# A change to a kernel

A Trainium2 kernel in raw Bass. Each change is traced through the code before it is run; then its result is given, and at the end why.

## The inputs

The reference program's inputs, by name, type and shape:

~~~text
x: float32 [10000, 512]
src: int32 [10000]
dst: int32 [10000]
L0_gnn_W1: float32 [512, 1024]
L0_gnn_a_src1: float32 [4, 256]
L0_gnn_a_dst1: float32 [4, 256]
L0_gnn_b1: float32 [1024]
L0_gnn_W2: float32 [1024, 1024]
L0_gnn_a_src2: float32 [4, 256]
L0_gnn_a_dst2: float32 [4, 256]
L0_gnn_b2: float32 [1024]
L0_gnn_Wfc: float32 [1024, 512]
L0_gnn_bfc: float32 [512]
L0_ffn_Wg: float32 [512, 8]
L0_ffn_W1: float32 [8, 512, 64]
L0_ffn_b1: float32 [8, 64]
L0_ffn_W2: float32 [8, 64, 512]
L0_ffn_b2: float32 [8, 512]
~~~

## The kernel

This version passes the check below. Parts that the changes do not touch are left out, as marked.

~~~python
from contextlib import ExitStack
import concourse.bass as bass
from concourse import mybir
F32 = mybir.dt.float32
F32R = mybir.dt.float32r
BF16 = mybir.dt.bfloat16
I32 = mybir.dt.int32
ALU = mybir.AluOpType
ACT = mybir.ActivationFunctionType
AX = mybir.AxisListType
ds = bass.ds
P = 128
EPS = 1e-5
SLOPE = 0.2
BIG = 1e30
HEADS = 4
# ... lines 17 to 31 left out
        self.q, self.b, self.h, self.phase = q, b, h, phase
        self.Q, self.T = q + pairs * phase, 2 * q + tiles * phase
# ... lines 34 to 42 left out
class Space:
    def __init__(self, nc, start):
        self.nc, self.start, self.end = nc, start, (start + 31) // 32 * 32
    def take(self, name, shape, dt=F32):
        tensor = self.nc.alloc_sbuf_tensor_at(name, shape, dt, offset=self.end)
        size = 2 if dt == BF16 else 4
        for n in shape[1:]:
            size *= n
        self.end += (size + 31) // 32 * 32
        return tensor
    def pair(self, name, shape):
        return [self.take(f"{name}_{part}", shape, F32R) for part in ("hi", "lo")]
def wait(eng, sem, value):
    if not isinstance(value, int) or value > 0:
        eng.wait_ge(sem, value)
def early(eng, value):
    return value if isinstance(value, int) else eng.snap(eng.to_reg(value))
def gnn_ffn_kernel(nc, x, src, dst, w1, as1, ad1, b1, w2, as2, ad2, b2, wfc, bfc, wg, f1, fb1, f2, fb2, out):
    N, D = x.shape
    E = src.shape[0]
    HC = w1.shape[1]
# ... lines 64 to 67 left out
    PAIRS = -(-TILES // 2)
# ... lines 69 to 83 left out
    assert E < OVMUL and COLS * OVMUL < 1 << 24
# ... lines 85 to 90 stand in the diff
        def sem(name):
            return ctx.enter_context(nc.semaphore(name))
        banks01 = ctx.enter_context(nc.psum_tensor("banks01", [P, 2, 512], F32))
        bank2 = ctx.enter_context(nc.psum_tensor("bank2", [P, 512], F32))
        banks34 = ctx.enter_context(nc.psum_tensor("banks34", [P, 2, 512], F32))
        bank5 = ctx.enter_context(nc.psum_tensor("bank5", [P, 512], F32))
        banks67 = ctx.enter_context(nc.psum_tensor("banks67", [P, 2, 512], F32))
        bank = [banks01[:, 0, :], banks01[:, 1, :], bank2[:, :], banks34[:, 0, :], banks34[:, 1, :], bank5[:, :],
                banks67[:, 0, :], banks67[:, 1, :]]
        base = Space(nc, nc.sbuf_base)
        ident = base.take("ident", [P, P])
        iota_pair = base.take("iota_pair", [P, 2 * P])
# ... lines 103 to 109 stand in the diff
        absent = base.take("absent", [P, PAIRS, 2, 2])
        ov_start = base.take("ov_start", [1, PAIRS + 8], I32)
        gidx = base.take("gidx", [P, 4], I32)
        small_f = [base.take(f"small_f{b}", [P, 128]) for b in range(2)]
        stat_c = base.take("stat_c", [P, 2, 12])
        gate_f = base.take("gate_f", [P, 2, 16])
        weights_b = Space(nc, base.end)
        w2_hi = weights_b.take("w2_hi", [P, KH, ROW], F32R)
        w2_raw = Space(nc, weights_b.end).take("w2_raw", [P, KH, ROW])
        w2_lo = weights_b.take("w2_lo", [P, KH, ROW], F32R)
        weights_c = Space(nc, base.end)
# ... lines 121 to 123 left out
        assert weights_c.end <= weights_b.end
        agg = Space(nc, weights_b.end)
        GS = agg.pair("GS", [P, HC])
        mixed = [agg.take(f"mixed{u}", [P, HC]) for u in range(2)]
# ... lines 128 to 133 stand in the diff
        OH = [agg.take(f"OH{b}", [P, 2 * P], F32R) for b in range(2)]
        NM = agg.take("NM", [P, 2 * P])
        ohT = agg.take("ohT", [P, 2, P])
        only_b = Space(nc, agg.end)
        wfc_raw = only_b.take("wfc_raw", [P, KH, D])
        feed_raw = Space(nc, only_b.end)
        f1_raw = feed_raw.take("f1_raw", [P, KD, 2, FG])
        f2_raw = feed_raw.take("f2_raw", [P, KF, D])
        biases = only_b.end
        b1_bc = only_b.take("b1_bc", [P, HC])
# ... lines 144 to 180 left out
        earlier = placement.take("earlier", [P, BLK, BLK], BF16)
# ... lines 182 to 224 left out
        small = [Small(f) for f in small_f]
# ... lines 226 to 232 left out
        consts, edges_in, bias_in = sem("consts"), sem("edges_in"), sem("bias_in")
# ... lines 234 to 240 left out
        f_raw_in, wfc_in, wc_hi_done, wc_lo_done, fb2_sum, c_const = (sem(n) for n in (
            "f_raw_in", "wfc_in", "wc_hi_done", "wc_lo_done", "fb2_sum", "c_const"))
# ... lines 243 to 248 left out
        stored1 = [sem(f"stored1_{u}") for u in range(2)]
# ... lines 250 to 259 stand in the diff
         so_agg, so_den, so_sum, mo_staged, so_staged) = (sem(n) for n in (
# ... lines 261 to 266 left out
        (fc_done, x2_done, c_stats, c_root, xn_done, c_xT, xT2_hi, xT2_lo, f1_done, c_top, c_squash, c_prob, ffn_in,
         gelu_done, gsum_done, c_gT, gT_hi, gT_lo, f2_done, out_sum) = (sem(n) for n in (
             "fc_done", "x2_done", "c_stats", "c_root", "xn_done", "c_xT", "xT2_hi", "xT2_lo", "f1_done", "c_top",
             "c_squash", "c_prob", "ffn_in", "gelu_done", "gsum_done", "c_gT", "gT_hi", "gT_lo", "f2_done", "out_sum"))
        def pair_of(q, phase):
            return Pair(q, q % 2, q // 2, phase, PAIRS, TILES) if 0 <= q < PAIRS else None
# ... lines 273 to 283 left out
        def g1_count(s):
            return 16 * (s.h + 1 + HALFP * s.phase)
        def g0_count(s):
            return 32 * (s.h + 1) + s.phase * (32 * HALFP - 16 * s.b) - (16 if s.last else 0)
        def alone(eng, *waits):
            waits = [(sem_, early(eng, value)) for sem_, value in waits]
            if not all(isinstance(value, int) for _, value in waits):
                eng.wait_ge(consts, 1)
            for sem_, value in waits:
                wait(eng, sem_, value)
# ... lines 294 to 308 left out
        with nc.Block() as block:
            @block.sync
            def _(sp):
# ... lines 312 to 321 left out
                def others_load(j):
                    wait(sp, alike_found, j - 1)
                    sp.dma_start(others[j % 2][0:EROWS, :, :].rearrange("p r c -> p (r c)"),
                                 dst[j * PROWS * EC:(j + 1) * PROWS * EC].partition_broadcast(EROWS)).then_inc(others_in[j % 2], 16)
# ... lines 326 to 577 left out
            def _(pe):
# ... lines 579 to 661 left out
                pe.transpose(bank[4][:, 0:2 * KH], a_row[:, :], ident[0:2 * KH, 0:2 * KH]).then_inc(a_turned, 1)
# ... lines 663 to 667 left out
                for t in range(1, TILES):
# ... lines 669 to 671 left out
                        turn(t + 1)
# ... lines 673 to 688 stand in the diff
                    for u in range(2):
                        ins = pe.transpose(ohT_ps[:, u, :], OH[s.b][:, u * P:(u + 1) * P].bitcast(F32), ident[:, :])
                    ins.then_inc(onehotT, 1)
                def target_values(s):
                    pe.wait_ge(onehotT_copied, s.Q + 1)
                    pe.wait_ge(ad_ready, s.Q + 1)
                    pe.wait_ge(soft, 8 * s.Q + 5)
                    for u in range(2):
                        ins = pe.matmul(edge_ps, ohT[:, u, :], small[s.b].rhs8[:, u, :], start=(u == 0), stop=(u == 1))
                    ins.then_inc(edge_rhs, 1)
                def sum_weights(s):
                    pe.wait_ge(edge_weight, s.Q + 1)
# ... lines 701 to 704 left out
                def aggregate(s, u, banks=3):
                    pe.wait_ge(scaled_lo, 4 * s.Q + 4)
# ... lines 707 to 721 left out
                def dense(s, u, ks):
                    for k in ks:
                        if k % 4 == 0:
                            pe.wait_ge(relu_hi, 2 * (s.T + u) + 1 + k // 4)
                            pe.wait_ge(relu_lo, 2 * (s.T + u) + 1 + k // 4)
                        if 0 < k < KH - 1:
                            three([bank[5 + i][:, 0:W3] for i in range(3)], hT[u], (w2_hi, w2_lo), k, KH - 1, thirds)
                            continue
                        for i in range(3):
                            if k == 0:
                                wait(pe, h2_done, 3 * (s.T + u - 1) + i + 1)
                            ins = three([bank[5 + i][:, 0:W3]], hT[u], (w2_hi, w2_lo), k, KH - 1, [thirds[i]])
                            if k == KH - 1:
                                ins.then_inc(dense_done, 1)
# ... lines 736 to 743 left out
                def overflow_sum(s):
                    with Over(pe, s, total) as (g, k):
                        other = OH[1 - s.b]
                        pe.wait_ge(so_match, k + 1)
                        pe.wait_ge(norm, s.Q * 4 + 2)
# ... lines 749 to 762 left out
                        for u in s.us:
                            for i, part in enumerate(GS):
                                for half in range(2):
                                    ins = pe.matmul(bank[(3, 6)[u] + half], other[:, u * P:(u + 1) * P],
# ... lines 767 to 769 left out
                pe.wait_ge(ov_ready, 1)
# ... lines 771 to 782 stand in the diff
                        aggregate(s, u, (3, 6)[u])
                    overflow_sum(s)
                def sequential_b(s):
# ... lines 786 to 790 left out
                        turn_mixed(s, u)
# ... lines 792 to 818 stand in the diff
                        dense(s, 0, (6, 7))
                        if n:
                            sum_weights(n)
                        if 1 in s.us:
                            dense(s, 1, (0, 1, 2))
                        if n:
                            aggregate(n, 0)
                        if 1 in s.us:
# ... lines 827 to 832 stand in the diff
                    fast_b()
# ... lines 834 to 841 stand in the diff
                            wait(pe, x2_done, s.t(u))
                        if k % 4 == 0:
                            pe.wait_ge(relu_hi, 2 * (s.T + u) + 1 + k // 4)
                            pe.wait_ge(relu_lo, 2 * (s.T + u) + 1 + k // 4)
# ... lines 846 to 854 stand in the diff
                        ins = pe.transpose(bank[u][:, k * P:(k + 1) * P], xn2[:, u, k * P:(k + 1) * P], ident[:, :])
                    ins.then_inc(c_xT, 1)
                def feed_in(s, u, finished, turned=1):
# ... lines 858 to 862 left out
                    for k in range(KD):
                        for i, (l, r) in enumerate(((hi, f1_hi), (hi, f1_lo), (lo, f1_hi))):
                            for j in range(2):
# ... lines 866 to 874 stand in the diff
                def feed_out(s, u, read):
                    wait(pe, ffn_in, 2 * read)
                    pe.wait_ge(gT_hi, s.t(u) + 1)
                    pe.wait_ge(gT_lo, s.t(u) + 1)
                    for k in range(KF):
                        ins = three([bank[6 + u]], gT[u], (f2_hi, f2_lo), k, KF - 1, [(0, D)])
                    ins.then_inc(f2_done, 1)
                def sequential_c(s):
# ... lines 883 to 887 left out
                        turn_mixed(s, u)
# ... lines 889 to 911 stand in the diff
                            aggregate(s, 1)
                        if n:
                            target_values(n)
                        if q == 1:
                            pe.wait_ge(wc_hi_done, 3)
                            pe.wait_ge(wc_lo_done, 3)
# ... lines 918 to 924 stand in the diff
                            turn_mixed(s, 1)
# ... lines 926 to 934 left out
                            feed_in(p, 1, p.t(0))
# ... lines 936 to 942 stand in the diff
                            turn_mixed(n, 0)
# ... lines 944 to 950 stand in the diff
                    pe.wait_ge(wc_hi_done, 3)
                    pe.wait_ge(wc_lo_done, 3)
                    pe.wait_ge(c_const, 1)
                    over_pairs(pe, 1, sequential_c)
            @block.vector
            def _(v):
# ... lines 957 to 983 left out
                def place_find(j):
# ... lines 985 to 989 left out
                    v.tensor_tensor((alike if j else alike_any)[0:R, :, :], others[j % 2][0:R, :, :],
                                    dst_i[0:R, :].unsqueeze(1).to_broadcast(full), ALU.is_equal).then_inc(alike_found, 1)
# ... lines 992 to 1278 left out
                v.tensor_scalar(absent[:, :, :, 1], slot_loc[:, 0:MAIN].rearrange("p (q j) -> p q j", j=3)[:, :, 0:2],
                                0.0, -BIG, ALU.is_lt, ALU.mult).then_inc(meta_ready, 1)
                v.wait_ge(meta_ready, 3)
                v.wait_ge(ov_ready, 1)
                v.wait_ge(cleared, 1)
                total = overflow_total(v)
                def al_src(row):
                    return row[:, HC:HC + HEADS]
                def match(s):
# ... lines 1288 to 1299 stand in the diff
                    gone = (absent[:, s.q, :, :] if isinstance(s.q, int) else
                            absent[:, :, :, :].rearrange("p q u s -> p (q u s)")[:, ds(s.q * 4, 4)].rearrange("p (u s) -> p u s", u=2))
                    ad = H[:, :, 0, HC + HEADS:ROW]
                    v.wait_ge(h_in[s.b], h_count(s))
                    v.wait_ge(g0_in[s.b], g0_count(s))
                    v.tensor_tensor(m.X, H[:, :, :, HC:HC + HEADS], gone.unsqueeze(3).to_broadcast(four),
                                    ALU.add).then_inc(soft, 1)
                    v.wait_ge(soft, n + 1)
                    v.tensor_tensor(m.lsum, m.X[:, :, 0, :], m.X[:, :, 1, :], ALU.max).then_inc(soft, 1)
                    v.wait_ge(soft, n + 2)
                    v.wait_ge(edge_max, s.Q + 1)
                    v.tensor_tensor(m.lsum, m.lsum, m.amax, ALU.max).then_inc(soft, 1)
                    v.wait_ge(soft, n + 3)
                    v.tensor_tensor(m.lsum, m.lsum, ad, ALU.add).then_inc(soft, 1)
                    v.wait_ge(soft, n + 4)
                    shift = m.rhs8[:, :, HEADS:2 * HEADS]
                    v.scalar_tensor_tensor(shift, m.lsum, SLOPE, m.lsum, ALU.mult, ALU.max).then_inc(soft, 1)
                    v.tensor_tensor(m.X, m.X, ad.unsqueeze(2).to_broadcast(four), ALU.add).then_inc(soft, 1)
                    v.wait_ge(soft, n + 6)
                    v.scalar_tensor_tensor(m.X, m.X, SLOPE, m.X, ALU.mult, ALU.max).then_inc(soft, 1)
                    v.wait_ge(soft, n + 7)
                    v.tensor_tensor(m.X, m.X, shift.unsqueeze(2).to_broadcast(four), ALU.subtract).then_inc(soft, 1)
                def logits(z, row, sem_, n):
                    v.tensor_tensor(z, al_src(row), edge_ps[:, 0:HEADS], ALU.add).then_inc(sem_, 1)
# ... lines 1324 to 1326 left out
                    v.tensor_tensor(z, z, edge_ps[:, HEADS:2 * HEADS], ALU.subtract).then_inc(sem_, 1)
                    v.wait_ge(sem_, n + 3)
                    v.tensor_scalar(z, z, 0.0, None, ALU.min).then_inc(sem_, 1)
                def edge_logits(s):
                    v.wait_ge(g1_in[s.b], g1_count(s))
                    v.wait_ge(edge_rhs, s.Q + 1)
                    logits(small[s.b].z, G1[s.b], zed, 4 * s.Q)
                def scale_low(s):
                    for h in range(HEADS):
                        cols = slice(h * C, (h + 1) * C)
                        v.wait_ge(scaled_hi, 4 * s.Q + h + 1)
                        v.scalar_tensor_tensor(GS[1][:, cols], G1[s.b][:, cols], small[s.b].w1[:, h:h + 1],
                                               GS[0][:, cols].bitcast(F32), ALU.mult, ALU.subtract).then_inc(scaled_lo, 1)
                def sums(s):
                    m = small[s.b]
                    v.wait_ge(x_weight, s.Q + 1)
                    v.tensor_tensor(m.den, m.W[:, :, 0, :], m.W[:, :, 1, :], ALU.add).then_inc(norm, 1)
                    v.wait_ge(norm, 4 * s.Q + 1)
                    v.wait_ge(den_done, s.Q + 1)
                    v.tensor_tensor(m.den, m.den, den_ps, ALU.add).then_inc(norm, 1)
                def shares(s):
                    m = small[s.b]
                    v.wait_ge(norm, 4 * s.Q + 2)
                    v.reciprocal(m.rden, m.den).then_inc(norm, 1)
                    v.wait_ge(norm, 4 * s.Q + 3)
                    v.tensor_tensor(m.Wn, m.W, m.rden.unsqueeze(2).to_broadcast([P, 2, 2, HEADS]), ALU.mult).then_inc(norm, 1)
                def blend(s, u, whole=True):
                    T, H, m = s.T + u, HG[s.b], small[s.b]
                    v.wait_ge(norm, 4 * s.Q + 4)
# ... lines 1356 to 1391 left out
                def evict(s, u):
                    wait(v, stored2[u], 16 * s.q if u == 0 or not isinstance(s.q, int) else 16 * s.q)
                    for i in range(3):
                        a, z = i * W3, (i + 1) * W3
                        v.wait_ge(dense_done, 3 * (s.T + u) + i + 1)
                        v.tensor_tensor(rowb[u][:, a:z], bank[5 + i][:, 0:W3], b2_bc[:, a:z], ALU.add).then_inc(h2_done, 1)
                def overflow_maximum(s):
                    with Over(v, s, total) as (g, k):
# ... lines 1400 to 1407 left out
                        v.tensor_tensor(m.amax, m.amax, m.mxo, ALU.max).then_inc(mo_max, 1)
                        v.wait_ge(mo_max, k + 2)
                def overflow_sum(s):
                    with Over(v, s, total) as (g, k):
# ... lines 1412 to 1416 left out
                        logits(m.zo, row, so_z, early(v, k * 4))
                        for h in range(HEADS):
# ... lines 1419 to 1424 left out
                        v.wait_ge(so_sum, k + 1)
# ... lines 1426 to 1431 stand in the diff
                    edge_logits(s)
                    scale_low(s)
# ... lines 1434 to 1443 left out
                        evict(s, u)
# ... lines 1445 to 1450 stand in the diff
                    scale_low(s)
# ... lines 1452 to 1454 left out
                    mix(s, 0)
# ... lines 1456 to 1470 stand in the diff
                            edge_logits(n)
                        evict(s, 0)
                        if n:
                            scale_low(n)
                            sums(n)
                            shares(n)
                            blend(n, 0)
                            mix(n, 0)
                        if m:
# ... lines 1480 to 1485 stand in the diff
                            evict(s, 1)
# ... lines 1487 to 1492 stand in the diff
                    over_pairs(v, 0, sequential_b)
# ... lines 1494 to 1496 left out
                def feed_weights_low():
# ... lines 1498 to 1506 stand in the diff
                    v.tensor_tensor(x2[s.b][:, u, :], bank[5], xin[u][:, :], ALU.add).then_inc(x2_done, 1)
# ... lines 1508 to 1510 left out
                    alone(v, (c_stats, early(v, 2 * s.t(u) + 1)))
                    v.bn_aggr(stat_c[:, u, 6:8], stat_c[:, u, 0:6]).then_inc(c_stats, 1)
                def x2_low(s, u):
                    v.wait_ge(xT2_hi, s.t(u) + 1)
                    low_part(xT2[u][1][:, :, :], bank[u], xT2[u][0][:, :, :]).then_inc(xT2_lo, 1)
# ... lines 1516 to 1533 left out
                def gelu_low(s, u):
                    v.wait_ge(gT_hi, s.t(u) + 1)
                    low_part(gT[u][1][:, :, :], bank[u], gT[u][0][:, :, :]).then_inc(gT_lo, 1)
                def finish(s, u):
                    v.wait_ge(f2_done, s.t(u) + 1)
                    v.wait_ge(x2_biased[s.b][u], 16 * (s.h + 1))
                    v.tensor_tensor(x2[s.b][:, u, :], bank[6 + u], x2[s.b][:, u, :], ALU.add).then_inc(out_sum, 1)
                def sequential_c(s):
# ... lines 1542 to 1546 left out
                    for u in s.us:
# ... lines 1548 to 1550 left out
                        gelu_low(s, u)
# ... lines 1552 to 1564 stand in the diff
                        if n:
# ... lines 1566 to 1597 left out
                        if ptwo:
# ... lines 1599 to 1604 stand in the diff
                            relu_low(n, 0)
                        if two:
                            residual(s, 1)
                        if ptwo:
                            gelu_low(p, 1)
                        if n and 1 in n.us:
                            blend(n, 1)
# ... lines 1612 to 1617 left out
            def _(act):
                def high_part(out_, turned):
                    return act.copy(out_.rearrange("p k n -> p (k n)"), turned)
                def a_high(t):
                    act.wait_ge(xa_turned, t + 1)
                    wait(act, h1_done, t - 1)
                    high_part(xTa[t % 2][0][:, :, :], bank[t % 2]).then_inc(xTa_hi, 1)
                def a_evict(t):
# ... lines 1626 to 1628 left out
                    for i in range(3):
                        act.copy(rowa[u][:, i * W3:(i + 1) * W3], bank[2 + 3 * u + i][:, 0:W3]).then_inc(h1_out, 1)
                def w1_high(k):
                    act.wait_ge(w1_in[k], 16)
                    act.copy(w1_hi[:, k, 0:HC], w1_raw[:, k, 0:HC]).then_inc(w1_hi_done, 1)
# ... lines 1634 to 1641 left out
                act.copy(a_col[:, :, :].rearrange("p i c -> p (i c)"), bank[4][:, 0:2 * KH]).then_inc(a_copied, 1)
# ... lines 1643 to 1648 left out
                act.copy(w1_hi[:, :, HC:ROW], logit_ps.rearrange("p k i h -> p k (i h)")).then_inc(w1_hi_done, 1)
                for t in range(TILES):
# ... lines 1651 to 1654 left out
                    if t % 2 == 0 and 0 <= k < KH:
                        act.wait_ge(fold2, 8 * (k + 1))
# ... lines 1657 to 1670 stand in the diff
                def targets(s):
                    act.wait_ge(h_in[s.b], h_count(s))
                    wait(act, edge_rhs, s.Q2)
                    act.copy(small[s.b].rhs8[:, :, 0:HEADS], HG[s.b][:, :, 0, HC + HEADS:ROW]).then_inc(ad_ready, 1)
                def weigh_own(s):
                    act.wait_ge(soft, 8 * s.Q + 8)
                    act.activation(small[s.b].W, small[s.b].X, ACT.Exp).then_inc(x_weight, 1)
                def weigh(s):
                    act.wait_ge(zed, 4 * s.Q + 4)
                    act.activation(small[s.b].w1, small[s.b].z, ACT.Exp).then_inc(edge_weight, 1)
                def scale_high(s):
                    act.wait_ge(edge_weight, s.Q + 1)
                    wait(act, aggregated, s.T)
                    for h in range(HEADS):
                        cols = slice(h * C, (h + 1) * C)
                        act.activation(GS[0][:, cols], G1[s.b][:, cols], ACT.Copy,
                                       scale=small[s.b].w1[:, h:h + 1]).then_inc(scaled_hi, 1)
                def scale_first(s, u):
                    act.wait_ge(norm, 4 * s.Q + 4)
                    wait(act, blended, 4 * s.Tu[u])
                    for h in range(HEADS):
                        cols = slice(h * C, (h + 1) * C)
                        act.activation(T0[u][:, cols], HG[s.b][:, u, 1, cols], ACT.Copy,
                                       scale=small[s.b].Wn[:, u, 1, h:h + 1]).then_inc(t0_done, 1)
# ... lines 1695 to 1701 left out
                def relu(s, u):
                    consumed(s, u)
                    for half in range(2):
                        act.wait_ge(mixedT, 2 * (s.T + u) + 1 + half)
# ... lines 1706 to 1711 stand in the diff
                            ins = act.activation(AM[:, h, :], NM[:, :], ACT.Identity,
                                                 bias=G1[1 - s.b][:, HC + h:HC + h + 1])
                        ins.then_inc(mo_masked, 1)
                def overflow_sum(s):
                    with Over(act, s, total) as (g, k):
                        m = small[s.b]
                        act.wait_ge(so_T, k + 1)
                        act.copy(ohT[:, :, :].rearrange("p u e -> p (u e)"), bank[2][:, 0:2 * P]).then_inc(so_copied, 1)
# ... lines 1720 to 1724 left out
                        for h in range(HEADS):
                            cols = slice(h * C, (h + 1) * C)
# ... lines 1727 to 1735 stand in the diff
                    scale_high(s)
# ... lines 1737 to 1740 left out
                def sequential_b(s):
# ... lines 1742 to 1767 stand in the diff
                            for u in n.us:
# ... lines 1769 to 1775 stand in the diff
                    over_pairs(act, 0, sequential_b)
# ... lines 1777 to 1788 left out
                def x2_high(s, u):
                    act.wait_ge(c_xT, s.t(u) + 1)
                    wait(act, f1_done, s.t(u) - 1)
                    high_part(xT2[u][0][:, :, :], bank[u]).then_inc(xT2_hi, 1)
# ... lines 1793 to 1799 left out
                def gelu_high(s, u):
                    act.wait_ge(c_gT, s.t(u) + 1)
                    wait(act, f2_done, s.t(u) - 1)
                    high_part(gT[u][0][:, :, :], bank[u]).then_inc(gT_hi, 1)
# ... lines 1804 to 1813 left out
                def fast_c():
                    prepare(pair_of(0, 1))
                    for q in range(PAIRS + 2):
                        o, p, s, n, m = (pair_of(q + i, 1) for i in (-2, -1, 0, 1, 2))
                        two, ptwo = s and 1 in s.us, p and 1 in p.us
                        if o and 1 in o.us:
# ... lines 1820 to 1826 stand in the diff
                            weigh_own(n)
# ... lines 1828 to 1830 left out
# ... lines 1831 to 1848 stand in the diff
                            gate_tanh(p, 1)
                        if p:
# ... lines 1851 to 1856 stand in the diff
                            relu(n, 0)
# ... lines 1858 to 1879 left out
~~~

## The check

Each version is built for the chip and then run in the instruction-level simulator with its race detector on. The run must end, and the outputs must be finite and agree with the reference within bounds. A version can fail by a data race, a semaphore race, a deadlock, NaN or inf, wrong values, a read of memory that it has not written, or a refusal by the build. The simulator fills memory that was never written with NaN and refuses most reads of bytes that still belong to an earlier tile.

## Change 1, to the kernel above

~~~diff
--- before.py
+++ after.py
@@ -85,6 +85,7 @@
     table1 = nc.dram_tensor("table1", (ROWS, ROW), F32, kind="Internal").ap()
     table2 = nc.dram_tensor("table2", (ROWS, ROW), F32, kind="Internal").ap()
     slots_dram = nc.dram_tensor("slots", (P * COLS, 2), I32, kind="Internal").ap()
+    rows_dram = nc.dram_tensor("rows", (P, HEADS), F32, kind="Internal").ap()
     elect_dram = nc.dram_tensor("elect", ((ROWS + P) * LANES, 1), I32, kind="Internal").ap()
     ctx = ExitStack()
     with ctx:
@@ -103,7 +104,9 @@
         fb1_bc = base.take("fb1_bc", [P, 2, FH])
         bfc_bc = base.take("bfc_bc", [P, D])
         fb2_twice = base.take("fb2_twice", [P, D])
+        fb2_end = base.end
         fb2_sb = base.take("fb2_sb", [EX, D])
+        slot_rows = Space(nc, fb2_end).take("slot_rows", [P, P, HEADS])
         ones_ex = base.take("ones_ex", [EX, P])
         slot_meta = base.take("slot_meta", [P, COLS, 2], I32)
         slot_loc = base.take("slot_loc", [P, COLS])
@@ -128,6 +131,7 @@
         T0 = [agg.take(f"T0_{u}", [P, HC]) for u in range(2)]
         hT = [agg.pair(f"hT{u}", [P, KH, P]) for u in range(2)]
         AM = agg.take("AM", [P, HEADS, 2 * P])
+        AM_nodes = AM[:, :, :].rearrange("p h e -> p (h e)").rearrange("p (u h e) -> p u h e", u=2, h=HEADS)
         gathered = agg.end
         HG = [agg.take(f"HG{b}", [P, 2, 2, ROW]) for b in range(2)]
         G1 = [agg.take(f"G1_{b}", [P, ROW]) for b in range(2)]
@@ -250,10 +254,10 @@
         a_stats, xna_ready, xa_turned, xTa_hi, xTa_lo, h1_done, h1_out = (sem(n) for n in (
             "a_stats", "xna_ready", "xa_turned", "xTa_hi", "xTa_lo", "h1_done", "h1_out"))
         h_in, g0_in, g1_in = ([sem(f"{n}{b}") for b in range(2)] for n in ("h_in", "g0_in", "g1_in"))
-        (cleared, index_staged, onehot, nomatch, masked, maskedT, edge_max, soft, ad_ready, x_weight, onehotT,
+        (cleared, index_staged, onehot, nomatch, masked, posted, rows_in, edge_max, soft, ad_ready, x_weight, onehotT,
          onehotT_copied, edge_rhs, zed, edge_weight, den_done, norm, scaled_hi, scaled_lo, aggregated, t0_done,
          self_part, blended, mix_done, mixedT, relu_hi, relu_lo) = (sem(n) for n in (
-             "cleared", "index_staged", "onehot", "nomatch", "masked", "maskedT", "edge_max", "soft", "ad_ready",
+             "cleared", "index_staged", "onehot", "nomatch", "masked", "posted", "rows_in", "edge_max", "soft", "ad_ready",
              "x_weight", "onehotT", "onehotT_copied", "edge_rhs", "zed", "edge_weight", "den_done", "norm", "scaled_hi",
              "scaled_lo", "aggregated", "t0_done", "self_part", "blended", "mix_done", "mixedT", "relu_hi", "relu_lo"))
         (mo_in, mo_match, mo_masked, mo_T, mo_reduced, mo_max, so_in, so_match, so_T, so_copied, so_edge, so_z, so_w, so_hi, so_lo,
@@ -673,16 +677,6 @@
                     if t % 2 == 0:
                         beside(t // 2)
                     product(t)
-                def turn_masked(s, done=None):
-                    pe.wait_ge(masked, s.Q + 1)
-                    wait(pe, edge_max, s.Q)
-                    if done is not None:
-                        wait(pe, gT_hi, done)
-                        wait(pe, gT_lo, done)
-                    for u in range(2):
-                        for h in range(HEADS):
-                            ins = pe.transpose(bank[u][:, h * P:(h + 1) * P], AM[:, h, u * P:(u + 1) * P], ident[:, :])
-                    ins.then_inc(maskedT, 1)
                 def turn_onehot(s):
                     wait(pe, norm, 4 * s.Q)
                     pe.wait_ge(onehot, s.Q + 1)
@@ -771,12 +765,14 @@
                 pe.wait_ge(w2_hi_done, KH)
                 pe.wait_ge(w2_lo_done, KH)
                 pe.wait_ge(h1_out, 3 * TILES)
+                pe.wait_ge(bias_in, 16 * 5)
+                pe.matmul(bank[7], ones_ex[:, :], fb2_sb[:, :], start=True, stop=True).then_inc(fb2_sum, 1)
                 total = overflow_total(pe)
+                pe.wait_ge(c_const, 1)
                 def sequential_head(s):
                     wait(pe, relu_lo, 2 * s.T)
-                    turn_masked(s)
+                    turn_onehot(s)
                     overflow_maximum(s)
-                    turn_onehot(s)
                     target_values(s)
                     sum_weights(s)
                     for u in s.us:
@@ -792,27 +788,22 @@
                     for u in s.us:
                         dense(s, u, range(KH))
                 def prepare(s):
-                    turn_masked(s)
                     turn_onehot(s)
                     target_values(s)
                     sum_weights(s)
                     aggregate(s, 0)
                     turn_mixed(s, 0)
+                    turn_onehot(pair_of(1, s.phase))
                 def fast_b():
                     prepare(pair_of(0, 0))
                     for q in range(PAIRS):
-                        s, n = pair_of(q, 0), pair_of(q + 1, 0)
+                        s, n, m = (pair_of(q + i, 0) for i in (0, 1, 2))
                         dense(s, 0, (0, 1))
                         if 1 in s.us:
                             aggregate(s, 1)
-                        dense(s, 0, (2,))
-                        if n:
-                            turn_masked(n)
-                        dense(s, 0, (3,))
+                        dense(s, 0, (2, 3))
                         if 1 in s.us:
                             turn_mixed(s, 1)
-                        if n:
-                            turn_onehot(n)
                         dense(s, 0, (4, 5))
                         if n:
                             target_values(n)
@@ -827,6 +818,8 @@
                             dense(s, 1, (3, 4))
                         if n:
                             turn_mixed(n, 0)
+                        if m:
+                            turn_onehot(m)
                         if 1 in s.us:
                             dense(s, 1, (5, 6, 7))
                 with pe.If(total < 1):
@@ -834,8 +827,6 @@
                 with pe.If(0 < total):
                     over_pairs(pe, 0, sequential_b)
                 pe.wait_ge(h2_done, 3 * TILES)
-                pe.wait_ge(bias_in, 16 * 5)
-                pe.matmul(bank[7], ones_ex[:, :], fb2_sb[:, :], start=True, stop=True).then_inc(fb2_sum, 1)
                 def connect(s, u, ks):
                     for k in ks:
                         if k == 0:
@@ -846,9 +837,8 @@
                         ins = three([bank[5]], hT[u], (wfc_hi, wfc_lo), k, KH - 1, [(0, D)])
                     if ks[-1] == KH - 1:
                         ins.then_inc(fc_done, 1)
-                def turn_x2(s, u, maxima):
+                def turn_x2(s, u):
                     pe.wait_ge(xn_done, s.t(u) + 1)
-                    wait(pe, edge_max, maxima)
                     wait(pe, gT_hi, s.t(u) - 1)
                     wait(pe, gT_lo, s.t(u) - 1)
                     for k in range(KD):
@@ -866,9 +856,8 @@
                                 ins = pe.matmul(bank[6 + j][:, 0:FG], l[:, k, :], r[:, k, j, :], start=(k == 0 and i == 0),
                                                 stop=(k == KD - 1 and i == 2), skip_group_check=True)
                     ins.then_inc(f1_done, 1)
-                def turn_gelu(s, u, maxima):
+                def turn_gelu(s, u):
                     pe.wait_ge(gsum_done, s.t(u) + 1)
-                    wait(pe, edge_max, maxima)
                     for k in range(KF):
                         ins = pe.transpose(bank[u][:, k * P:(k + 1) * P], gsum[u][:, k * P:(k + 1) * P], ident[:, :])
                     ins.then_inc(c_gT, 1)
@@ -889,23 +878,20 @@
                     for u in s.us:
                         connect(s, u, range(KH))
                     for u in s.us:
-                        turn_x2(s, u, s.Q + 1)
+                        turn_x2(s, u)
                     for u in s.us:
                         feed_in(s, u, s.t(u), len(s.us) - u)
-                        turn_gelu(s, u, s.Q + 1)
+                        turn_gelu(s, u)
                         feed_out(s, u, s.t(u) + 1)
                 def fast_c():
                     prepare(pair_of(0, 1))
                     pe.wait_ge(wc_hi_done, 1)
                     pe.wait_ge(wc_lo_done, 1)
                     for q in range(PAIRS + 2):
-                        o, p, s, n = (pair_of(q + i, 1) for i in (-2, -1, 0, 1))
+                        o, p, s, n, m = (pair_of(q + i, 1) for i in (-2, -1, 0, 1, 2))
                         two, ptwo = s and 1 in s.us, p and 1 in p.us
                         if s:
                             connect(s, 0, range(0, 4))
-                        if n:
-                            turn_masked(n, 2 * (q - 1))
-                            turn_onehot(n)
                         if o and 1 in o.us:
                             feed_out(o, 1, o.t(0) + 2)
                         if two:
@@ -918,7 +904,7 @@
                             pe.wait_ge(c_const, 1)
                         if p:
                             for u in p.us:
-                                turn_x2(p, u, PAIRS + min(q + 2, PAIRS))
+                                turn_x2(p, u)
                         if s:
                             connect(s, 0, range(4, KH))
                         if two:
@@ -936,7 +922,9 @@
                         if two:
                             connect(s, 1, range(4, 6))
                         if p:
-                            turn_gelu(p, 0, PAIRS + min(q + 2, PAIRS))
+                            turn_gelu(p, 0)
+                        if m:
+                            turn_onehot(m)
                         if two:
                             connect(s, 1, range(6, KH))
                         if n:
@@ -944,7 +932,7 @@
                         if p:
                             feed_out(p, 0, p.t(0) + len(p.us))
                         if ptwo:
-                            turn_gelu(p, 1, PAIRS + min(q + 2, PAIRS))
+                            turn_gelu(p, 1)
                 with pe.If(total < 1):
                     fast_c()
                 with pe.If(0 < total):
@@ -1288,12 +1276,18 @@
                     wait(v, aggregated, s.T2)
                     loc_ = slot_loc[:, 3 * s.q + 2:3 * s.q + 3] if isinstance(s.q, int) else slot_loc[:, ds(s.q * 3 + 2, 1)]
                     v.tensor_scalar(OH[s.b][:, :], iota_pair[:, :], loc_, None, ALU.is_equal).then_inc(onehot, 1)
+                def strangers(s):
+                    v.wait_ge(onehotT, s.Q + 1)
                     wait(v, masked, s.Q)
-                    v.tensor_scalar(NM[:, :], iota_pair[:, :], loc_, -BIG, ALU.not_equal, ALU.mult).then_inc(nomatch, 1)
+                    v.tensor_scalar(NM[:, :], bank[2][:, 0:2 * P], -1.0, BIG, ALU.add, ALU.mult).then_inc(nomatch, 1)
                 def maximum(s):
-                    v.wait_ge(maskedT, s.Q + 1)
-                    v.tensor_reduce(small[s.b].amax, banks01[:, :, :].rearrange("p u (h e) -> p u h e", h=HEADS), AX.X,
-                                    ALU.max).then_inc(edge_max, 1)
+                    v.wait_ge(rows_in, 16 * (s.Q + 1))
+                    alone(v, (nomatch, early(v, s.Q + 1)), (edge_max, early(v, s.Q)))
+                    v.tensor_tensor(AM_nodes, slot_rows.rearrange("p e h -> p h e").unsqueeze(1).to_broadcast([P, 2, HEADS, P]),
+                                    NM[:, :].rearrange("p (u e) -> p u e", u=2).unsqueeze(2).to_broadcast([P, 2, HEADS, P]),
+                                    ALU.add).then_inc(masked, 1)
+                    alone(v, (masked, early(v, s.Q + 1)))
+                    v.tensor_reduce(small[s.b].amax, AM_nodes, AX.X, ALU.max).then_inc(edge_max, 1)
                 def shifts(s):
                     m, n, H = small[s.b], 8 * s.Q, HG[s.b]
                     four = [P, 2, 2, HEADS]
@@ -1426,6 +1420,7 @@
                         v.wait_ge(so_agg, k + 2)
                 def sequential_head(s):
                     match(s)
+                    strangers(s)
                     maximum(s)
                     overflow_maximum(s)
                     shifts(s)
@@ -1445,6 +1440,7 @@
                 def prepare(s):
                     n = pair_of(1, s.phase)
                     match(s)
+                    strangers(s)
                     maximum(s)
                     shifts(s)
                     edge_logits(s)
@@ -1456,15 +1452,16 @@
                     relu_low(s, 0)
                     match(n)
                     blend(s, 1)
+                    strangers(n)
                 def fast_b():
                     prepare(pair_of(0, 0))
                     for q in range(PAIRS):
                         s, n, m = (pair_of(q + i, 0) for i in (0, 1, 2))
+                        if n:
+                            maximum(n)
+                            shifts(n)
                         if 1 in s.us:
                             mix(s, 1)
-                        if n:
-                            maximum(n)
-                            shifts(n)
                         if 1 in s.us:
                             relu_low(s, 1)
                         if n:
@@ -1480,6 +1477,8 @@
                             match(m)
                         if n:
                             relu_low(n, 0)
+                        if m:
+                            strangers(m)
                         if n and 1 in n.us:
                             blend(n, 1, whole=False)
                         if 1 in s.us:
@@ -1487,6 +1486,9 @@
                         if n and 1 in n.us:
                             blend_first(n, 1)
                 v.wait_ge(bias_in, 16 * 5)
+                v.wait_ge(fb2_sum, 1)
+                v.tensor_scalar(fb2_twice[:, :], bank[7], 2.0, None, ALU.mult).then_inc(c_const, 1)
+                v.wait_ge(c_const, 1)
                 with v.If(total < 1):
                     fast_b()
                 with v.If(0 < total):
@@ -1498,9 +1500,6 @@
                     weight_low(f1_lo, f1_raw, f1_hi, 2)
                     weight_low(f2_lo, f2_raw, f2_hi, 3)
                 weight_low(wfc_lo, wfc_raw, wfc_hi, 1)
-                v.wait_ge(fb2_sum, 1)
-                v.tensor_scalar(fb2_twice[:, :], bank[7], 2.0, None, ALU.mult).then_inc(c_const, 1)
-                v.wait_ge(c_const, 1)
                 def residual(s, u):
                     v.wait_ge(fc_done, s.t(u) + 1)
                     alone(v, (x_biased[u], 16 * (s.q + 1)), (out_stored[s.b][u], 16 * s.h))
@@ -1552,13 +1551,13 @@
                         finish(s, u)
                 def fast_c():
                     prepare(pair_of(0, 1))
+                    maximum(pair_of(1, 1))
                     for q in range(PAIRS + 2):
                         o, p, s, n, m = (pair_of(q + i, 1) for i in (-2, -1, 0, 1, 2))
                         two, ptwo = s and 1 in s.us, p and 1 in p.us
                         if o:
                             finish(o, 0)
                         if n:
-                            maximum(n)
                             shifts(n)
                         if o and 1 in o.us:
                             finish(o, 1)
@@ -1599,6 +1598,9 @@
                             gate(p, 1)
                         if p:
                             gelu_low(p, 0)
+                        if m:
+                            strangers(m)
+                            maximum(m)
                         if ptwo:
                             gelu_sum(p, 1)
                         if n:
@@ -1657,14 +1659,15 @@
                         act.copy(w2_hi[:, k, :], w2_raw[:, k, :]).then_inc(w2_hi_done, 1)
                 act.wait_ge(ov_ready, 1)
                 act.wait_ge(cleared, 1)
+                act.wait_ge(fb2_sum, 1)
                 total = overflow_total(act)
-                def mask(s):
-                    act.wait_ge(g1_in[s.b], g1_count(s))
-                    act.wait_ge(nomatch, s.Q + 1)
-                    wait(act, maskedT, s.Q)
-                    for h in range(HEADS):
-                        ins = act.activation(AM[:, h, :], NM[:, :], ACT.Identity, bias=G1[s.b][:, HC + h:HC + h + 1])
-                    ins.then_inc(masked, 1)
+                def post(s):
+                    alone(act, (g1_in[s.b], g1_count(s)), (rows_in, 16 * s.Q))
+                    act.dma_start(rows_dram, G1[s.b][:, HC:HC + HEADS]).then_inc(posted, 16)
+                def fetch(s):
+                    alone(act, (posted, 16 * (s.Q + 1)), (masked, s.Q))
+                    act.dma_start(slot_rows.rearrange("p e h -> p (e h)"),
+                                  rows_dram.rearrange("e h -> (e h)").partition_broadcast(P)).then_inc(rows_in, 16)
                 def spread(s):
                     act.wait_ge(onehotT, s.Q + 1)
                     act.copy(ohT[:, :, :].rearrange("p u e -> p (u e)"), bank[2][:, 0:2 * P]).then_inc(onehotT_copied, 1)
@@ -1706,6 +1709,7 @@
                         act.activation(hT[u][0][:, 4 * half:4 * half + 4, :].rearrange("p k n -> p (k n)"), bank[3 + half],
                                        ACT.Relu).then_inc(relu_hi, 1)
                 def overflow_maximum(s):
+                    alone(act, (edge_max, s.Q + 1))
                     with Over(act, s, total) as (g, k):
                         act.wait_ge(mo_match, k + 1)
                         for h in range(HEADS):
@@ -1727,9 +1731,10 @@
                             act.activation(GS[0][:, cols], G1[1 - s.b][:, cols], ACT.Copy,
                                            scale=m.wo[:, h:h + 1]).then_inc(so_hi, 1)
                 def sequential_head(s):
-                    mask(s)
+                    post(s)
+                    fetch(s)
+                    spread(s)
                     overflow_maximum(s)
-                    spread(s)
                     targets(s)
                     weigh_own(s)
                     weigh(s)
@@ -1742,26 +1747,32 @@
                     sequential_head(s)
                 def prepare(s):
                     n = pair_of(1, s.phase)
-                    mask(s)
+                    post(s)
+                    spread(s)
+                    fetch(s)
                     targets(s)
-                    spread(s)
                     weigh_own(s)
                     weigh(s)
                     scale_high(s)
+                    post(n)
                     scale_first(s, 0)
+                    fetch(n)
                     relu(s, 0)
                     scale_first(s, 1)
-                    mask(n)
+                    spread(n)
                 def fast_b():
                     prepare(pair_of(0, 0))
                     for q in range(PAIRS):
                         s, n, m = (pair_of(q + i, 0) for i in (0, 1, 2))
                         if n:
                             targets(n)
+                        if m:
+                            post(m)
                         if 1 in s.us:
                             relu(s, 1)
-                        if n:
-                            spread(n)
+                        if m:
+                            fetch(m)
+                        if n:
                             weigh_own(n)
                             weigh(n)
                             scale_high(n)
@@ -1769,7 +1780,7 @@
                                 scale_first(n, u)
                             relu(n, 0)
                         if m:
-                            mask(m)
+                            spread(m)
                 with act.If(total < 1):
                     fast_b()
                 with act.If(0 < total):
@@ -1820,7 +1831,6 @@
                             gelu_high(o, 1)
                         if n:
                             targets(n)
-                            spread(n)
                         if ptwo:
                             normalise(p, 1)
                         if n:
@@ -1831,18 +1841,20 @@
                         if n:
                             weigh(n)
                             scale_high(n)
+                        if m:
+                            post(m)
                         if two:
                             relu(s, 1)
                         if q == 0:
                             feed_weights_high()
-                        if m:
-                            mask(m)
                         if p:
                             gate_tanh(p, 0)
                         if s:
                             normalise(s, 0)
                         if p:
                             gelu(p, 0)
+                        if m:
+                            fetch(m)
                         if n:
                             scale_first(n, 0)
                         if ptwo:
@@ -1851,6 +1863,8 @@
                             gelu_high(p, 0)
                         if n and 1 in n.us:
                             scale_first(n, 1)
+                        if m:
+                            spread(m)
                         if ptwo:
                             gelu(p, 1)
                         if n:
~~~

### Trace

1. Hunks in order.
- `rows_dram` (P, 4) is added in DRAM.
- `slot_rows` [P, P, 4] is placed at `fb2_end`, over `fb2_sb`.
- `AM_nodes` is a view of `AM`.
- Semaphore `maskedT` goes; `posted` and `rows_in` come.
- PE: `turn_masked` goes, the `fb2_sum` matmul into bank 7 moves ahead of phase B, `turn_onehot` runs one pair earlier, and the `edge_max` waits leave `turn_x2` and `turn_gelu`.
- Vector: `strangers` reads bank 2 into `NM`, `maximum` adds and reduces in SBUF, and `fb2_twice` moves up.
- Scalar: `mask` becomes `post` and `fetch` DMAs, `spread` moves earlier, and an `edge_max` wait enters `overflow_maximum`.

2. Space. `slot_rows` takes 128*4*4 = 2048 bytes per partition. The `fb2_sum` matmul writes all 512 columns of `bank[7]` from `fb2_sb[:, :]`, so D = 512 and `fb2_sb` also takes 2048 bytes. `ones_ex` starts exactly after both. Growth is zero.

3. Can `slot_rows` be written while `fb2_sb` is still read? The only writer is `fetch`, on the scalar queue after `act.wait_ge(fb2_sum, 1)`. That increment sits on the matmul that reads `fb2_sb`, and PE waits for `bias_in` 80 first. The overlap is ordered.

4. The moved matmul and bank 7. Its last phase A readers are the copies from `bank[2 + 3 * u + i]`, whose last increments are covered by `pe.wait_ge(h1_out, 3 * TILES)`. Vector reads bank 7 and increments `c_const`, and PE waits for `c_const` 1 before phase B. Could the new waits form a circle? Vector already waited for `bias_in` 80 before `fast_b`, and the old `mask` could not start before vector's `nomatch`. The bias loads therefore cannot need phase B work. The `w2_hi` and `w2_lo` waits of PE also preceded phase B. No circle appears.

5. Values. `OH[e, n]` is 1 for a match, so bank 2 holds [node, (u e)]. `(x - 1) * BIG` gives 0 on a match and -1e30 elsewhere. `slot_rows[p, e, h]` holds `G1[e, HC + h]` on every partition, because (e h) is flattened and broadcast. `AM_nodes[p, u, h, e]` is their sum: 2*4*128 = 1024 elements, equal to `AM`'s 4*256. Reduction over e gives [P, 2, 4], the same shape and meaning as before.

6. Operand rules. `strangers` has one PSUM input and an fp32 SBUF output. The add has three free dims, like `m.X` with `four`. Its SBUF inputs start at partition 0, so there is no split-quadrant pair. The DMAs touch only SBUF and DRAM, keep dtype, and increment by 16. `slot_rows.rearrange` is called on the tensor itself, while other tensors are first sliced; no printed line settles whether that matters.

7. DRAM hand-off. For Q = 0: `post` waits for `g1_in`; `fetch` waits for `posted` 16; vector waits for `rows_in` 16. For Q = 1: `post` waits for `rows_in` 16, so the read of `rows_dram` has landed, and `fetch` waits for `masked` 1, so `slot_rows` has been consumed. The issuing engine waits for the full count each time, which is what the Trainium skill's DMA page demands. Only one DMA is in flight per semaphore. For the last pair the counts are 16*Q and Q in the same pattern.

8. G1 reuse: does the gather of pair m overwrite G1 under the `post` of s? The gather's waits are left out. However, `scale_low(s)` follows `edge_rhs`, which follows `soft` 8Q+5, then `edge_max`, then `rows_in`, then `posted`. Anything waiting on the old last reader of G1 is past the `post`.

9. `NM` and `AM` reuse. `strangers` waits for `masked` s.Q before writing `NM`. `maximum` waits for `nomatch` Q+1 and `edge_max` Q, then `masked` Q+1 before the reduce, which covers vector's own read-after-write. In the overflow path the scalar engine writes `AM` after `alone(act, (edge_max, s.Q + 1))`.

10. Bank 2. `turn_onehot(m)` waits for `norm` 4*m.Q, hence after `sums(n)` read `den_ps` and after `edge_logits(n)`. `target_values` writes after `soft` 8Q+5, hence after `strangers`. PE against either reader is ordered. What of `spread` and `strangers`? Both wait for `onehotT` Q+1, with no wait for each other, and read `bank[2][:, 0:2 * P]`: scalar read beside vector read, unordered. The Trainium skill's PSUM page says that on silicon such a pair raises a collision. In `prepare`, pair 0, the two can really start together. There is no write between them, so memory contents do not depend on order. Whether the detector counts read against read is not shown, so this stays open.

11. Phase B progress, q = 0. Vector: `maximum(1)` needs the `fetch` from `prepare`. PE: `target_values(1)` needs `spread(1)`, done at the end of `prepare`. Scalar: `post(2)`, `relu(0,1)`, then `fetch(2)` needing `masked` 2, from `maximum(1)`. PE reaches `turn_onehot(2)` after `turn_mixed(1, 0)`; it needs `match(2)` and `shares(1)`, both earlier on vector. `strangers(2)` comes before `evict(0, 1)`, and PE needs no evict of tile 1 before that transpose. A middle trip is the same; on the last trip n and m are None.

12. `prepare`: PE's last `turn_onehot(1)` needs `norm` 4 and `onehot` 2. Vector gives `match(n)` before `strangers(n)`, and the scalar's `spread(n)` is last. No cycle.

13. Phase C: does `match(m)` precede `strangers(m)` on vector? Its line is left out. Old `mask(m)` preceded `gelu_high(p, 0)` on the scalar engine and needed `match(m)`; vector's `gelu_low(p, 0)` needs `gelu_high(p, 0)`. In the passing order `match(m)` thus stands before `gelu_low(p, 0)`, after which `strangers(m)` is placed. By `scale_first(n, 0)`, `shares(n)` is also earlier. PE's `turn_onehot(m)` directly follows `turn_gelu(p, 0)`, which `gelu_low(p, 0)` already required. `fetch(m)` needs `masked` from `maximum(n)`, one trip back; for n = 1 the added `maximum(pair_of(1, 1))` supplies it.

14. Removed PE waits. `edge_max` guarded banks 0 and 1, which main-path maxima no longer use. `gT_hi` and `gT_lo` waits remain in `turn_x2` and `feed_out`. In the sequential path, overflow transposes into these banks are consumed before `soft` 8Q+5, which `target_values` awaits before `turn_x2`.

15. Sequential head: scalar runs `post`, `fetch`, `spread`, then waits for `edge_max`. Vector runs `match`, `strangers`, `maximum`; PE transposes first. Every wait has a producer that is not behind it. Registers go through `alone`, `wait` or a plain `wait_ge` as before.

16. Weighing. Values, space, hand-offs and progress close. The riskiest new access is vector's read of bank 2 in `strangers`: PE's writes are closed by `soft` 8Q+5 and `norm` 4Q, but the scalar read beside it is unordered, and would matter only if read-read bank sharing is flagged. The forecast is a pass, with a bank conflict as the main alternative.

Verdict before the run: it passes the check (chance of passing: 66 in 100).

### Result

The version failed with a data race.

~~~text
PsumBankConflict: PSUM bank conflict (core 0): Activation READ(bank2) and the earlier DVE READ(bank2) both use PSUM bank 2, partitions 0-31, and nothing orders them: the earlier instruction is DVE instruction #1027 and engine Activation is only synchronized with DVE instructions through #1026.
Prior Instruction I-33024 : DVE TensorScalarPtr wait:S[onehotT]>=1 out=[dt.float32@NM_92_set:[[256, 128], [1, 256]]] in=[dt.float32@bank2_set:[[512, 128], [1, 256]], -1, 1000000000000000000000000000000] op0=AluOpType.add reverse0=False op1=AluOpType.mult reverse1=False apply_transpose=False is_tensor_scalar_addr=False is_scalar_tensor_tensor=False is_tensor_tensor_scan=False negate_second_output=False  update:S[nomatch]++1
Current Instruction I-48488 : ACT TensorCopy wait:S[onehotT]>=1 out=[dt.float32@ohT_93_set:[[256, 128], [1, 256]]] in=[dt.float32@bank2_set:[[512, 128], [1, 256]]]  update:S[onehotT_copied]++1
~~~

## Trying a fix

Step 10 found it: DVE #1027 is `strangers` for pair 0, the current Activation copy is `spread`, and both wait only for `onehotT` 1 on bank 2. One reader must follow the other; `strangers` waiting for `onehotT_copied` lets `spread` depend on nothing new.

~~~diff
--- before.py
+++ after.py
@@ -1278,5 +1278,5 @@
                     v.tensor_scalar(OH[s.b][:, :], iota_pair[:, :], loc_, None, ALU.is_equal).then_inc(onehot, 1)
                 def strangers(s):
-                    v.wait_ge(onehotT, s.Q + 1)
+                    v.wait_ge(onehotT_copied, s.Q + 1)
                     wait(v, masked, s.Q)
                     v.tensor_scalar(NM[:, :], bank[2][:, 0:2 * P], -1.0, BIG, ALU.add, ALU.mult).then_inc(nomatch, 1)
~~~

The copy follows `onehotT`, so the new wait also covers the PE write and separates both reads. In phase B, `spread(m)` needs nothing behind `strangers(m)`; in phase C only `scale_first(n, 1)` stands between `gelu_high(p, 0)` and it, with its inputs likely earlier on vector. Counts match at one copy per pair. The main risk is a fault hidden behind this early stop, in the DMA hand-off or a left-out wait. Chance of passing: 77 in 100.

The patched version passed the check.

The pass confirms that this one wait orders the two reads of bank 2 and that no second fault was hidden in the simulated run; the patched version was not run on a chip. It cures the fault and keeps the whole change. It gives up the overlap of the two reads. A `nomatch` wait for `s.Q + 1` in `spread` would give the opposite order. The forecast's word on `scale_first(n, 1)` and its inputs rests partly on left-out lines, as its "likely" says.

## Why change 1 failed

The deciding rule is that two engines may not access one PSUM bank and quadrant unordered, even when both only read. The Trainium skill's PSUM page states it, "reads against reads included". In the passing kernel `NM` came from `iota_pair` in SBUF, so `spread` was the only reader of the transposed one-hot in bank 2.

The fault matters on a chip too. The same page reports that overlapping ScalarE and VectorE reads raise `PSUM_COLLISION` and mostly return wrong data.

The trace in hindsight. Step 10 named the exact pair, then left the point open with "Whether the detector counts read against read is not shown". Step 16 forecast a pass on that basis, and its clause that the unordered read "would matter only if read-read bank sharing is flagged" is false, because the collision is a fault of the chip and not only of the check.

The skill page cited in step 10 includes two readers. The two printed waits on `onehotT`, with no wait between the readers, were therefore enough to forecast the conflict.

The order argument in step 10 also misses the hazard: colliding reads can return wrong data although no write stands between them. The failing run stopped at this conflict and did not test the later phases. The patched version ran to the end and passed, which agrees with the progress arguments of steps 11 to 13, with the `onehotT` wait in `strangers` replaced by one on `onehotT_copied`.

To carry over. When a change gives a PSUM result a second reader on another engine, look for a wait between the two reads; two waits on the same producer count do not order them, and unordered read against read on one bank and quadrant is a conflict.
